# Reordering of the weight-split prologue, early tile steps and the start of the gated FFN across ACT, DVE and PE

A Trainium2 kernel in raw Bass, reviewed for correctness before it was run.

## The reference

~~~python
import numpy as np
import jax
import jax.numpy as jnp
def _softmax(x, axis=-1):
    return jax.nn.softmax(x, axis=axis)
def _gelu(x):
    return jax.nn.gelu(x, approximate=True)
def _silu(x):
    return jax.nn.silu(x)
def _sigmoid(x):
    return jax.nn.sigmoid(x)
def _layernorm(x, axis=-1, eps=1e-05):
    m = jnp.mean(x, axis=axis, keepdims=True)
    v = jnp.var(x, axis=axis, keepdims=True)
    return (x - m) / jnp.sqrt(v + eps)
def _scatter_add(tgt, idx, src, axis=0):
    return tgt.at[idx].add(src)
def _segment_sum(src, seg, n):
    return jax.ops.segment_sum(src, seg, n)
kernel_name = 'mk_adaln_ffn_d2_seqx_r4_9e93fd'
def setup_inputs(seed: int=0):
    np.random.seed(seed)
    _w = jnp.asarray
    def _rec_inputs():
        import jax
        import jax.numpy as jnp
        _rk = jax.random.key(seed)
        x = -0.000125 + 0.9999 * jax.random.normal(jax.random.fold_in(_rk, 1), (32, 64, 1024), jnp.float32)
        _lenS = 64 - jax.random.randint(jax.random.fold_in(_rk, 7), (32,), 0, max(1, 64 // 4) + 1, jnp.int32)
        _lenS2 = 64 - jax.random.randint(jax.random.fold_in(_rk, 8), (32,), 0, max(1, 64 // 4) + 1, jnp.int32)
        cond_128 = 0.0061147 + 1.02565 * jax.random.normal(jax.random.fold_in(_rk, 11), (32, 128), jnp.float32)
        fside_S_0 = -0.022604 + 0.987366 * jax.random.normal(jax.random.fold_in(_rk, 12), (64,), jnp.float32)
        return (x, cond_128, fside_S_0)
    x, cond_128, fside_S_0 = _rec_inputs()
    def _L0_cond_setup():
        import jax, jax.numpy as jnp
        import numpy as np
        K = 8
        T = 1.0
        D_EMBD = 128
        IN_C = 64
        OUT_C = 64
        BS = 32
        H = 1024
        HID = 128
        key = jax.random.key(seed)
        ks = jax.random.split(key, 10)
        s = lambda fan_in: 1.0 / np.sqrt(fan_in)
        return {'x': jax.random.normal(ks[0], (BS, IN_C, H), dtype=jnp.float32), 'embedding': jax.random.normal(ks[1], (BS, D_EMBD), dtype=jnp.float32), 'W0': jax.random.normal(ks[2], (D_EMBD, HID), dtype=jnp.float32) * s(D_EMBD), 'b0': jnp.zeros((HID,), dtype=jnp.float32), 'W1': jax.random.normal(ks[3], (HID, HID), dtype=jnp.float32) * s(HID), 'b1': jnp.zeros((HID,), dtype=jnp.float32), 'W2': jax.random.normal(ks[4], (HID, K), dtype=jnp.float32) * s(HID), 'b2': jnp.zeros((K,), dtype=jnp.float32), 'weight': jax.random.normal(ks[5], (K, OUT_C, IN_C, 1), dtype=jnp.float32) * s(IN_C), 'bias_k': jax.random.normal(ks[6], (K, OUT_C), dtype=jnp.float32) * 0.1}
    _L0_cond_all = _L0_cond_setup()
    _L0_cond_in = {k: v for k, v in _L0_cond_all.items() if k in ('W0', 'b0', 'W1', 'b1', 'W2', 'b2', 'weight', 'bias_k')}
    del _L0_cond_all
    def _L0_ffn_setup():
        import jax, jax.numpy as jnp
        import numpy as np
        B, T, D_IN, D_OUT = (8, 512, 1024, 1024)
        N_LORAS, RANK = (16, 32)
        SCALING = 1.0
        key = jax.random.key(seed)
        ks = jax.random.split(key, 8)
        std = 1.0 / D_IN ** 0.5
        x = jax.random.normal(ks[0], (B, T, D_IN), dtype=jnp.float32)
        idx = jax.random.randint(ks[1], (B,), 0, N_LORAS)
        gate = jax.nn.one_hot(idx, N_LORAS, dtype=jnp.float32)
        kernel = jax.random.normal(ks[2], (D_IN, D_OUT), dtype=jnp.float32) * std
        bias = jnp.zeros((D_OUT,), dtype=jnp.float32)
        lora_A = jax.random.normal(ks[3], (N_LORAS, RANK, D_IN), dtype=jnp.float32) * std
        lora_B = jax.random.normal(ks[4], (N_LORAS, D_OUT, RANK), dtype=jnp.float32) * 0.01
        lora_A_shared = jax.random.normal(ks[5], (RANK, D_IN), dtype=jnp.float32) * std
        lora_B_shared = jax.random.normal(ks[6], (D_OUT, RANK), dtype=jnp.float32) * 0.01
        return {'x': x, 'gate': gate, 'kernel': kernel, 'bias': bias, 'lora_A': lora_A, 'lora_B': lora_B, 'lora_A_shared': lora_A_shared, 'lora_B_shared': lora_B_shared}
    _L0_ffn_all = _L0_ffn_setup()
    _L0_ffn_in = {k: v for k, v in _L0_ffn_all.items() if k in ('gate', 'kernel', 'bias', 'lora_A', 'lora_B', 'lora_A_shared', 'lora_B_shared')}
    del _L0_ffn_all
    def _L1_cond_setup():
        import jax, jax.numpy as jnp
        import numpy as np
        from jax import lax
        N, C_IN, L = (32, 64, 1024)
        C_OUT, K, GROUPS = (64, 9, 4)
        C_DIM, PAD, STRIDE = (128, 4, 1)
        key = jax.random.key(seed)
        k1, k2, k3, k4, k5 = jax.random.split(key, 5)
        x = jax.random.normal(k1, (N, C_IN, L), dtype=jnp.float32)
        c = jax.random.normal(k2, (N, C_DIM), dtype=jnp.float32)
        weight = jax.random.normal(k3, (C_OUT, C_IN // GROUPS, K), dtype=jnp.float32)
        c_weight = jax.random.normal(k4, (C_OUT, C_DIM), dtype=jnp.float32)
        bias = jax.random.normal(k5, (C_OUT,), dtype=jnp.float32)
        return {'x': x, 'c': c, 'weight': weight, 'c_weight': c_weight, 'bias': bias}
    _L1_cond_all = _L1_cond_setup()
    _L1_cond_in = {k: v for k, v in _L1_cond_all.items() if k in ('weight', 'c_weight')}
    del _L1_cond_all
    def _L1_ffn_setup():
        import jax, jax.numpy as jnp
        import numpy as np
        M = 1024
        K = 1024
        def _make_2to4_mask(key, shape):
            scores = jax.random.normal(key, shape)
            g = scores.reshape(shape[0], shape[1] // 4, 4)
            rank = jnp.argsort(jnp.argsort(-jnp.abs(g), axis=-1), axis=-1)
            return (rank < 2).reshape(shape).astype(jnp.float32)
        key = jax.random.key(seed)
        k_x, k_w12, k_b12, k_w3, k_b3, k_m = jax.random.split(key, 6)
        x = jax.random.normal(k_x, (4, 512, K), dtype=jnp.float32)
        w12_dense = jax.random.normal(k_w12, (2 * M, K), dtype=jnp.float32) * (1.0 / np.sqrt(K))
        mask12 = _make_2to4_mask(k_m, (2 * M, K))
        w12 = w12_dense * mask12
        b12 = jax.random.normal(k_b12, (2 * M,), dtype=jnp.float32) * 0.01
        w3 = jax.random.normal(k_w3, (M, M), dtype=jnp.float32) * (1.0 / np.sqrt(M))
        b3 = jax.random.normal(k_b3, (M,), dtype=jnp.float32) * 0.01
        return {'x': x, 'w12': w12, 'b12': b12, 'w3': w3, 'b3': b3}
    _L1_ffn_all = _L1_ffn_setup()
    _L1_ffn_in = {k: v for k, v in _L1_ffn_all.items() if k in ('w12', 'b12', 'w3', 'b3')}
    del _L1_ffn_all
    return {'x': x, 'cond_128': cond_128, 'fside_S_0': fside_S_0, 'L0_cond_W0': _L0_cond_in['W0'], 'L0_cond_b0': _L0_cond_in['b0'], 'L0_cond_W1': _L0_cond_in['W1'], 'L0_cond_b1': _L0_cond_in['b1'], 'L0_cond_W2': _L0_cond_in['W2'], 'L0_cond_b2': _L0_cond_in['b2'], 'L0_cond_weight': _L0_cond_in['weight'], 'L0_cond_bias_k': _L0_cond_in['bias_k'], 'L0_ffn_gate': _L0_ffn_in['gate'], 'L0_ffn_kernel': _L0_ffn_in['kernel'], 'L0_ffn_bias': _L0_ffn_in['bias'], 'L0_ffn_lora_A': _L0_ffn_in['lora_A'], 'L0_ffn_lora_B': _L0_ffn_in['lora_B'], 'L0_ffn_lora_A_shared': _L0_ffn_in['lora_A_shared'], 'L0_ffn_lora_B_shared': _L0_ffn_in['lora_B_shared'], 'L1_cond_weight': _L1_cond_in['weight'], 'L1_cond_c_weight': _L1_cond_in['c_weight'], 'L1_ffn_w12': _L1_ffn_in['w12'], 'L1_ffn_b12': _L1_ffn_in['b12'], 'L1_ffn_w3': _L1_ffn_in['w3'], 'L1_ffn_b3': _L1_ffn_in['b3']}
def reference(x, cond_128, fside_S_0, L0_cond_W0, L0_cond_b0, L0_cond_W1, L0_cond_b1, L0_cond_W2, L0_cond_b2, L0_cond_weight, L0_cond_bias_k, L0_ffn_gate, L0_ffn_kernel, L0_ffn_bias, L0_ffn_lora_A, L0_ffn_lora_B, L0_ffn_lora_A_shared, L0_ffn_lora_B_shared, L1_cond_weight, L1_cond_c_weight, L1_ffn_w12, L1_ffn_b12, L1_ffn_w3, L1_ffn_b3):
    import jax
    import jax.numpy as jnp
    def _L0_cond_ref(x, embedding, W0, b0, W1, b1, W2, b2, weight, bias_k):
        import jax, jax.numpy as jnp
        import numpy as np
        K = 8
        T = 1.0
        D_EMBD = 128
        IN_C = 64
        OUT_C = 64
        BS = 32
        H = 1024
        HID = 128
        h = jax.nn.gelu(embedding @ W0 + b0, approximate=False)
        h = jax.nn.gelu(h @ W1 + b1, approximate=False)
        att = jax.nn.softmax((h @ W2 + b2) / T, axis=-1)
        agg_w = jnp.einsum('bk,koi->boi', att, weight[..., 0])
        agg_b = att @ bias_k
        out = jnp.einsum('boi,bih->boh', agg_w, x) + agg_b[:, :, None]
        return out
    def _L0_ffn_ref(x, gate, kernel, bias, lora_A, lora_B, lora_A_shared, lora_B_shared):
        import jax, jax.numpy as jnp
        import numpy as np
        B, T, D_IN, D_OUT = (8, 512, 1024, 1024)
        N_LORAS, RANK = (16, 32)
        SCALING = 1.0
        base_out = jnp.matmul(x, kernel) + bias
        b = gate.shape[0]
        x_flat = x.reshape(b, -1, x.shape[-1])
        A_eff = jnp.einsum('bn,nri->bri', gate, lora_A)
        B_eff = jnp.einsum('bn,nor->bor', gate, lora_B)
        Ax = jnp.einsum('bri,bti->btr', A_eff, x_flat)
        delta_flat = jnp.einsum('bor,btr->bto', B_eff, Ax)
        Ax_s = jnp.einsum('ri,bti->btr', lora_A_shared, x_flat)
        delta_flat = delta_flat + jnp.einsum('or,btr->bto', lora_B_shared, Ax_s)
        delta = delta_flat.reshape(x.shape[:-1] + (kernel.shape[-1],))
        return base_out + (SCALING * delta).astype(base_out.dtype)
    def _L1_cond_ref(x, c, weight, c_weight, bias):
        import jax, jax.numpy as jnp
        import numpy as np
        from jax import lax
        N, C_IN, L = (32, 64, 1024)
        C_OUT, K, GROUPS = (64, 9, 4)
        C_DIM, PAD, STRIDE = (128, 4, 1)
        out = lax.conv_general_dilated(x, weight, window_strides=(STRIDE,), padding=[(PAD, PAD)], dimension_numbers=('NCH', 'OIH', 'NCH'), feature_group_count=GROUPS)
        ctx = jnp.einsum('nd,od->no', c, c_weight)
        out = out + ctx[:, :, None] + bias[None, :, None]
        return out
    def _L1_ffn_ref(x, w12, b12, w3, b3):
        import jax, jax.numpy as jnp
        import numpy as np
        M = 1024
        K = 1024
        def _make_2to4_mask(key, shape):
            scores = jax.random.normal(key, shape)
            g = scores.reshape(shape[0], shape[1] // 4, 4)
            rank = jnp.argsort(jnp.argsort(-jnp.abs(g), axis=-1), axis=-1)
            return (rank < 2).reshape(shape).astype(jnp.float32)
        x12 = jnp.einsum('bsk,mk->bsm', x, w12) + b12
        x1, x2 = jnp.split(x12, 2, axis=-1)
        x4 = jax.nn.silu(x1) * x2
        return jnp.einsum('bsm,nm->bsn', x4, w3) + b3
    x = x + _L0_ffn_ref(_L0_cond_ref(x, cond_128, L0_cond_W0, L0_cond_b0, L0_cond_W1, L0_cond_b1, L0_cond_W2, L0_cond_b2, L0_cond_weight, L0_cond_bias_k), L0_ffn_gate, L0_ffn_kernel, L0_ffn_bias, L0_ffn_lora_A, L0_ffn_lora_B, L0_ffn_lora_A_shared, L0_ffn_lora_B_shared)
    x = x + _L1_ffn_ref(_L1_cond_ref(x, cond_128, L1_cond_weight, L1_cond_c_weight, fside_S_0), L1_ffn_w12, L1_ffn_b12, L1_ffn_w3, L1_ffn_b3)
    return x
_drawn_inputs = setup_inputs
def setup_inputs(seed=0):
    import zlib
    import numpy as np
    out = dict(_drawn_inputs(seed))
    spreads = {'L0_cond_b0': (0.0, 0.684),
     'L0_cond_b1': (0.0, 0.408),
     'L0_cond_b2': (0.0, 0.386),
     'L0_ffn_bias': (0.0, 0.1)}
    factors = {'L0_ffn_gate': 2.992,
     'L0_ffn_lora_A': 3.154,
     'L0_ffn_lora_B': 3.152,
     'L0_ffn_lora_A_shared': 3.193,
     'L0_ffn_lora_B_shared': 3.174,
     'L1_ffn_b12': 64.0,
     'L1_ffn_b3': 64.0}
    for name, (base, spread) in spreads.items():
        noise = np.random.default_rng([zlib.crc32(name.encode()), seed]).standard_normal(out[name].shape)
        drawn = base * np.exp(spread * noise) if base else spread * noise
        out[name] = jnp.asarray(drawn.astype(out[name].dtype))
    for name, factor in factors.items():
        out[name] = (out[name] * factor).astype(out[name].dtype)
    return out
~~~

## The kernel before

This version passed the check below.

Parts that the change does not touch are left out, as marked.

~~~python
import numpy as np
import concourse.bass as bass
from concourse import mybir
from contextlib import ExitStack
F32 = mybir.dt.float32
F32R = mybir.dt.float32r
ALU = mybir.AluOpType
ACT = mybir.ActivationFunctionType
AX = mybir.AxisListType
P = 128
NB, NC, NL = 32, 64, 1024
ROWS = NB * NC
TILES = ROWS // P
KT = NL // P
HALF = 512
NE, ND = 8, 128
NG, ROWS_G = 8, ROWS // 8
TG = ROWS_G // P
NLORA, RANK = 16, 32
OC = 4
NPART = NC // OC
OCT, R8 = 4, 8
PH, BLK = 8, NL // 8
CG, GRP, TAPS = 16, 4, 9
PAD = TAPS // 2
RB = ROWS // HALF
NJ = NL // P
def layered_kernel(nc, x, cond, fside, c0_w0, c0_b0, c0_w1, c0_b1, c0_w2, c0_b2, c0_weight, c0_bias_k,
# ... lines 29 to 33 left out
    x1_dram = nc.dram_tensor("x1_scratch", [ROWS, NL], F32).ap()
    h_dram = nc.dram_tensor("h_scratch", [NJ, P, ROWS], F32).ap()
    lb_dram = nc.dram_tensor("lora_b_scratch", [NG + 1, 2, RANK, NL], F32).ap()
    bias_dram = nc.dram_tensor("bias_scratch", [2, ROWS], F32).ap()
    ctx = ExitStack()
    with ctx:
        BASE = -(-nc.sbuf_base // 64) * 64
        def at(name, shape, kb, dt=F32):
            return nc.alloc_sbuf_tensor_at(name, shape, dt, offset=BASE + int(kb * 1024))
        def sem(name):
            return ctx.enter_context(nc.semaphore(name))
        wk_hi = at("wk_hi", [P, KT, NL], 0, F32R)
        wk_lo = at("wk_lo", [P, KT, NL], 32, F32R)
        NA = (NG + 1) * RANK
# ... lines 48 to 117 left out
        ps = ctx.enter_context(nc.psum_tensor("ps", [P, 8 * HALF], F32))
# ... lines 119 to 186 left out
        N_RING = 8
        LA_BANKS, LB_BANKS = (4, 5, 6, 7), (4, 5, 7, 6)
        RAW_LBS, RAW_LB = KT, KT + 1
        RAW_LB_IN = {(RAW_LB + c) % 4: 16 * ((RAW_LB + c) // 4) + 64 for c in range(4)}
        LB_FIRST, LB_NEXT = 96, 48
# ... lines 192 to 202 left out
        def _(sp):
# ... lines 204 to 319 left out
            with sp.Fori(0, 3) as i:
                for k in range(2):
                    sp.wait_ge(conv_mm, i * 8 + 4 * k + 4)
                    load_x8(i * 2 + 2 + k, k)
            def store_h(j, rb):
                sp.wait_ge(h_made, j * 4 + rb + 5)
                sp.dma_start(h_dram[ds(j, 1), :, rb * HALF:(rb + 1) * HALF].rearrange("a p r -> (a p) r"),
                             h_s[rb][:, :]).then_inc(h_stored[rb], 16)
            with sp.Fori(0, NJ - 1) as j:
                load_w12(j + 1)
# ... lines 330 to 339 left out
            load_w3(3)
            sp.wait_ge(g2_mm, 4 * NJ + 1)
            sp.wait_ge(h_stored[0], 16 * NJ)
            for t in range(2):
                load_h(t, t)
                load_x1(t, t)
            store_h(NJ - 1, 1)
            load_w3(4)
            load_w3(5)
            sp.wait_ge(g2_mm, 4 * NJ + 2)
            sp.dma_start(b3_s[:, :], b3.partition_broadcast(P)).then_inc(b3_in, 16)
            store_h(NJ - 1, 2)
            load_w3(6)
            load_w3(7)
            store_h(NJ - 1, 3)
            for rb in range(1, RB):
                sp.wait_ge(h_stored[rb], 16 * NJ)
            def store_out(t, s, made, cols=slice(0, NL)):
                sp.wait_ge(out_made, made)
                sp.dma_start(out_rows[ds(t * P, P), cols], res[s][:, cols]).then_inc(out_stored[s], 16)
            with sp.Fori(1, TILES // 2) as i:
                for s in range(2):
                    sp.wait_ge(h_lo_made, i * 2 + s - 1)
# ... lines 363 to 372 left out
        def _(pool):
# ... lines 374 to 386 left out
            for dst, src in ((cw_raw[:, :], c1_c_weight), (w9_raw[:, :, :], c1_weight),
                             (fside_s[:, :], fside.partition_broadcast(NB))):
                pool.dma_start(dst, src).then_inc(small_in, 16)
            def gather_la(g, s):
# ... lines 391 to 407 left out
            for t in range(2):
                pool.wait_ge(x_loaded[t], 16)
                x_plus_bias(t, t)
            with pool.Fori(0, 3) as i:
                for k in range(4):
                    if k in (0, 3):
# ... lines 414 to 436 left out
            for s in range(2):
                residual(s, 16, None)
            with pool.Fori(0, TILES // 2 - 1) as i:
                for s in range(2):
                    residual(s, i * 16 + 32, i * 16 + 16)
        @block.scalar
        def _(act):
            act.sem_inc(c_taken, 8)
            act.sem_inc(silu_made, 1)
            act.dma_start(w0_s[:, :], c0_w0).then_inc(cond_in, 16)
            with nc.allow_non_contiguous_dma(reason="a few columns of small arrays"):
                act.dma_start(b0_s[:, :], c0_b0.rearrange("(p a) -> p a", a=1)).then_inc(cond_in, 16)
                act.dma_start(b1_s[:, :], c0_b1.rearrange("(p a) -> p a", a=1)).then_inc(mlp_in, 16)
                act.dma_start(b2_s[:, :], c0_b2.partition_broadcast(NB)).then_inc(mlp_in, 16)
            act.wait_ge(consts_made, 2)
            act.activation(warm[:, :], ident[:, 0:1], ACT.Gelu)
            def la_hi_part(n):
                act.wait_ge(ring_mm, n + 1)
                act.activation(la_hi[:, 2 * n:2 * n + 2, 0:NG * RANK],
# ... lines 456 to 462 left out
            act.wait_ge(nmax_made, 1)
            act.activation(ex[:, :], lg[:, :], ACT.Exp, bias=nmax[:, :], accum_out=esum[:, :]).then_inc(exp_made, 1)
            def wk_hi_part(k):
                act.wait_ge(raw_in[k % 4], 16 * (k // 4 + 1))
                act.activation(wk_hi[:, k, :].rearrange("p (q b) -> p q b", q=PH),
                               raw[k % 4][:, :].rearrange("p (b q) -> p q b", q=PH), ACT.Copy).then_inc(wk_hi_made, 1)
            act.wait_ge(mix_zeroed, 1)
            act.wait_ge(mix_mm, 4)
            act.activation(mix[NC:, :, NC:].rearrange("p t (c o) -> p t c o", c=4), mix_result(1), ACT.Copy).then_inc(mix_made, 1)
            act.wait_ge(las_mm, 1)
            act.wait_ge(setup_chain, 7)
            act.activation(la_hi[:, :, NG * RANK:], bank(1)[:, 256:512].rearrange("p (k r) -> p k r", r=RANK),
                           ACT.Copy).then_inc(las_hi_made, 1)
            def split_y(t, s, a):
                act.wait_ge(u_mm, t + 1)
                for h in range(2):
                    act.wait_ge(y_taken, t * 2 + h + 1)
                    act.activation(y_hi[s][:, a, 4 * h:4 * h + 4, :].rearrange("p k r -> p (k r)"),
                                   y_f[h][:, :], ACT.Copy).then_inc(y_hi_made, 1)
            wk_hi_part(0)
            split_y(0, 0, 0)
            la_hi_part(0)
            la_hi_part(1)
            split_y(1, 0, 1)
            la_hi_part(2)
            la_hi_part(3)
            for k in range(1, KT):
                wk_hi_part(k)
            with nc.allow_non_contiguous_dma(reason="a few columns of small arrays"):
                act.dma_start(f_bias[:, :], f0_bias.partition_broadcast(P)).then_inc(fbias_in, 16)
                act.dma_start(b12_s[:, :, :], b12.rearrange("(h p j) -> p h j", h=2, j=NJ)).then_inc(b12_in, 16)
            act.wait_ge(lbs_turned, 1)
            act.activation(lbs_c[0][:, :].bitcast(F32R), lbs_t[:, :], ACT.Copy).then_inc(lbs_made, 1)
            act.wait_ge(lbs_stored, 32)
            for n in range(4):
                act.wait_ge(ring_mm, 4 + n + 1)
                act.activation(lb_part(0, n).bitcast(F32R), lb_result(n), ACT.Copy).then_inc(lb_hi_made, 1)
            with act.Fori(0, 3) as i:
                for k in range(2, 6):
                    split_y(i * 4 + k, (k // 2) % 2, k % 2)
            for k in range(2, 4):
                split_y(TILES - 4 + k, 1, k % 2)
            def w12_hi_part(j, s, first=False):
                for half in range(2):
                    act.wait_ge(turned, j * 2 + half + 1)
                    if half == 0 and not first:
                        act.wait_ge(g2_mm, j * 4)
                    act.activation(w12_hi[s][:, half, :, :].rearrange("p q m -> p (q m)"), w_t[half][:, :],
                                   ACT.Copy).then_inc(w_hi_made, 1)
            w12_hi_part(0, 0, True)
            with act.Fori(0, 4) as i:
                for k in range(8):
                    act.wait_ge(c_taken, i * 8 + k + 9)
                    act.activation(c_hi[:, ds(i, 1), :, k * NC:(k + 1) * NC].rearrange("p a q (g o) -> p (a q) g o", g=GRP),
                                   c_f[k % 4][:, :].rearrange("p (g q o) -> p q g o", g=GRP, q=PH),
                                   ACT.Copy).then_inc(c_hi_made, 1)
            def silu(j, rb):
                if rb == 0:
                    act.wait_ge(silu_made, j * 4 + 1)
                    act.activation(b1_j[:, :], b12_s[:, 0, ds(j, 1)], ACT.Copy).then_inc(b1_made, 1)
                    act.wait_ge(b1_made, j + 1)
                act.wait_ge(g1_mm, j * 4 + rb + 1)
                act.wait_ge(h_made, j * 4 + rb + 3)
                act.activation(silu_s[rb % 2][:, :], bank(2 * rb), ACT.Silu, bias=b1_j[:, :]).then_inc(silu_made, 1)
            def w3_hi_part(c):
                half, col = c // 4, (c % 4) * P
                act.wait_ge(turned, W12_USES + c + 1)
                act.activation(w3_hi[half][:, :, col:col + P], w_t[c % 2][:, :].rearrange("p (j n) -> p j n", j=NJ),
                               ACT.Copy).then_inc(w_hi_made, 1)
            act.wait_ge(conv_mm, NB)
            act.wait_ge(b12_in, 16)
            with act.Fori(0, 3) as i:
                for k in range(2):
                    j = i * 2 + k
                    silu(j, 0)
                    w12_hi_part(i * 2 + k + 1, 1 - k)
                    for rb in range(1, RB):
                        silu(j, rb)
            silu(6, 0)
            w12_hi_part(7, 1)
            for rb in range(1, RB):
                silu(6, rb)
            silu(7, 0)
            w3_hi_part(0)
            w3_hi_part(1)
            silu(7, 1)
            w3_hi_part(2)
            w3_hi_part(3)
            def h_hi_part(t, s, loaded):
                act.wait_ge(h_loaded[s], loaded)
                act.wait_ge(o_mm, t * 2 + 2)
# ... lines 554 to 556 left out
            h_hi_part(1, 1, 16)
            act.wait_ge(g2_mm, 4 * NJ + 3)
            for c in range(4, 8):
                w3_hi_part(c)
            silu(7, 3)
            with act.Fori(1, TILES // 2) as i:
                for s in range(2):
                    h_hi_part(i * 2 + s, s, i * 16 + 16)
        @block.vector
        def _(dve):
# ... lines 567 to 571 left out
            dve.sem_inc(x1_made, 2)
            dve.sem_inc(c_lo_made, 4)
            dve.sem_inc(h_made, 4)
            dve.sem_inc(out_made, 4)
# ... lines 576 to 579 left out
            dve.wait_ge(cond_t, 1)
            dve.tensor_copy(emb_t[:, :], bank(0)[:, 0:NB]).then_inc(emb_taken, 1)
            dve.wait_ge(gate_mm, 1)
            dve.tensor_copy(gate_c[:, :], bank(1)[:, 0:NG]).then_inc(gate_taken, 1)
            dve.wait_ge(gate_taken, 1)
            dve.tensor_tensor(gate_e[:, :, :], gate_c[:, :].unsqueeze(2).to_broadcast([P, NG, R8]),
                              m_r[-1][:, :].unsqueeze(1).to_broadcast([P, NG, R8]), ALU.mult).then_inc(gate_made, 1)
            def la_lo_part(n):
                dve.wait_ge(la_hi_made, n + 1)
                dve.tensor_tensor(la_lo[:, 2 * n:2 * n + 2, 0:NG * RANK], bank(LA_BANKS[n]).rearrange("p (a c) -> p a c", a=2),
                                  la_hi[:, 2 * n:2 * n + 2, 0:NG * RANK], ALU.subtract).then_inc(ring_taken, 1)
            def wk_lo_part(k):
                dve.wait_ge(wk_hi_made, k + 1)
                dve.tensor_tensor(wk_lo[:, k, :].rearrange("p (q b) -> p q b", q=PH),
# ... lines 594 to 597 left out
            dve.wait_ge(lg_mm, 1)
            link(dve.tensor_tensor(lg[:, :], bank(0)[0:NB, 128:136], b2_s[:, :], ALU.add))
            dve.reduce_max(nmax[:, :], lg[:, :], AX.X, negate=True).then_inc(nmax_made, 1)
            dve.wait_ge(exp_made, 1)
            link(dve.reciprocal(rsum[:, :], esum[:, :]))
            dve.tensor_scalar(att[:, :, :], ex[:, :].unsqueeze(2).to_broadcast([NB, NE, NPART]), rsum[:, :], None,
                              ALU.mult).then_inc(att_made, 1)
            dve.wait_ge(att_mm, 1)
            dve.tensor_tensor(att_s[:, :, :, :], bank(0)[:, 160:160 + NB].unsqueeze(1).unsqueeze(1).to_broadcast([P, 4, 4, NB]),
                              m_r[2][:, :].rearrange("p (c q) -> p q c", c=4).unsqueeze(3).to_broadcast([P, 4, 4, NB]),
                              ALU.mult).then_inc(att_taken, 1)
            dve.wait_ge(bias_mm, 1)
            dve.tensor_copy(yb_c[:, :], bank(0)[0:NB, 256:256 + NC]).then_inc(bias_made, 1)
            for q in range(4):
                dve.wait_ge(part_mm, q + 1)
# ... lines 613 to 623 left out
            dve.wait_ge(bias_mm, 2)
            dve.tensor_tensor(cb_c[:, :], bank(0)[0:NB, 320:320 + NC], fside_s[:, :], ALU.add).then_inc(bias_made, 1)
            dve.wait_ge(las_hi_made, 1)
            dve.tensor_tensor(la_lo[:, :, NG * RANK:], bank(1)[:, 256:512].rearrange("p (k r) -> p k r", r=RANK),
# ... lines 628 to 632 left out
            last.then_inc(taps_made, 1)
            def take_y(t, s, a, first=False):
                for h in range(2):
                    dve.wait_ge(y_mm, t * 2 + h + 1)
                    if not first:
                        dve.wait_ge(y_lo_made, t * 2 + h - 1)
                    dve.tensor_tensor(y_f[h][:, :].rearrange("p (k r) -> p k r", r=P),
                                      bank(h).rearrange("p (k r) -> p k r", r=P),
                                      y_bias[:, ds(t * P, P)].unsqueeze(1).to_broadcast([P, 4, P]), ALU.add).then_inc(y_taken, 1)
                for h in range(2):
                    dve.wait_ge(y_hi_made, t * 2 + h + 1)
                    dve.tensor_tensor(y_lo[s][:, a, 4 * h:4 * h + 4, :].rearrange("p k r -> p (k r)"),
                                      y_f[h][:, :], y_hi[s][:, a, 4 * h:4 * h + 4, :].rearrange("p k r -> p (k r)"),
                                      ALU.subtract).then_inc(y_lo_made, 1)
            def take_z(g, s, first=False):
                dve.wait_ge(z_mm, g + 1)
                if not first:
                    dve.wait_ge(u_mm, g * 2 + 2)
                z = bank(6)[:, 0:ROWS_G]
                dve.tensor_copy(z_1[s][:, :], z).then_inc(z_hi_made, 1)
                dve.wait_ge(z_hi_made, g + 1)
                for top in (0, 2 * RANK):
                    a, b = slice(top, top + RANK), slice(top + RANK, top + 2 * RANK)
                    dve.tensor_tensor(z_2[s][a, :], z[a, :], z_1[s][a, :], ALU.subtract)
                    last = dve.tensor_copy(z_2[s][b, :], z_1[s][a, :])
                last.then_inc(z_taken, 1)
            def take_x1(t, s):
                dve.wait_ge(u_mm, t + 5)
                dve.wait_ge(xb_made, t + 1)
                dve.tensor_tensor(x1_t[s][:, :], bank(2 + 2 * s, 2), x1_t[s][:, :], ALU.add).then_inc(x1_made, 1)
            wk_lo_part(0)
            dve.wait_ge(bias_loaded, 16)
            take_y(0, 0, 0, True)
            la_lo_part(0)
            la_lo_part(1)
            take_y(1, 0, 1)
            la_lo_part(2)
            la_lo_part(3)
            for k in range(1, KT):
                wk_lo_part(k)
            dve.wait_ge(raw_in[RAW_LBS % 4], 16 * (RAW_LBS // 4 + 1))
            dve.transpose(lbs_t[:, :].rearrange("p (q b o) -> p o q b", b=32, q=PH),
                          raw[RAW_LBS % 4][0:32, :].rearrange("p (o q r) -> p o q r", r=RANK, q=PH)).then_inc(lbs_turned, 1)
            dve.wait_ge(lbs_turned, 1)
            dve.sem_inc(raw_free, 1)
            for c in range(4):
                n = RAW_LB + c
                dve.wait_ge(raw_in[n % 4], RAW_LB_IN[n % 4])
                src = raw[n % 4][:, :].rearrange("p (n q k r) -> p k q n r", n=4, q=PH, k=OCT)
                for k in range(OCT):
                    last = dve.transpose(lb_t[:, k, c], src[:, k])
                last.then_inc(raw_free, 1)
                if c == 0:
                    dve.wait_ge(lbs_made, 1)
                    dve.tensor_tensor(lbs_c[1][:, :].bitcast(F32R), lbs_t[:, :], lbs_c[0][:, :], ALU.subtract).then_inc(lbs_made, 1)
            take_z(0, 0, True)
            for n in range(4):
                dve.wait_ge(lb_hi_made, n + 1)
                dve.tensor_tensor(lb_part(1, n).bitcast(F32R), lb_result(n), lb_part(0, n), ALU.subtract).then_inc(ring_taken, 1)
            take_y(2, 1, 0)
            take_x1(0, 0)
            take_y(3, 1, 1)
            take_x1(1, 1)
            take_z(1, 1, True)
            def take_group(i, k):
                t, g = i * 4 + 2 * k, i * 2 + k
                take_y(t + 2, 1 - k, 0)
                take_x1(t, 0)
                take_y(t + 3, 1 - k, 1)
                take_x1(t + 1, 1)
                take_z(g + 1, 1 - k)
            take_group(0, 1)
            with dve.Fori(1, 3) as i:
                for k in range(2):
                    take_group(i, k)
            take_y(14, 1, 0)
            take_x1(12, 0)
            take_y(15, 1, 1)
            take_x1(13, 1)
            take_z(7, 1)
            take_x1(14, 0)
            take_x1(15, 1)
            def turn(n_in, s, value, half, n_free):
# ... lines 716 to 721 left out
                dve.sem_inc(w_free, 1)
            def turn_w12(j, first=False):
                for half in range(2):
                    turn(j * 2 + half + 1, half, j * 64 + 64, half, None if first else j * 2 + half - 1)
            def w12_lo_part(j, s):
                for half in range(2):
# ... lines 728 to 730 left out
            def turn_w3(c):
                turn(W12_USES + c + 1, c % 2, 64 * (NJ + c // 2 + 1), c % 2, W12_USES + c - 1)
            def w3_lo_part(c):
                half, col = c // 4, (c % 4) * P
                dve.wait_ge(w_hi_made, W12_USES + c + 1)
                dve.tensor_tensor(w3_lo[half][:, :, col:col + P], w_t[c % 2][:, :].rearrange("p (j n) -> p j n", j=NJ),
                                  w3_hi[half][:, :, col:col + P], ALU.subtract).then_inc(w_lo_made, 1)
            turn_w12(0, True)
            w12_lo_part(0, 0)
            for s in range(2):
                dve.wait_ge(x1_stored[s], 16 * TILES // 2)
            def c_lo_part(i, k):
                dve.wait_ge(c_hi_made, i * 8 + k + 1)
                dve.tensor_tensor(c_lo[:, ds(i, 1), :, k * NC:(k + 1) * NC].rearrange("p a q (g o) -> p (a q) g o", g=GRP),
                                  c_f[k % 4][:, :].rearrange("p (g q o) -> p q g o", g=GRP, q=PH),
                                  c_hi[:, ds(i, 1), :, k * NC:(k + 1) * NC].rearrange("p a q (g o) -> p (a q) g o", g=GRP),
                                  ALU.subtract).then_inc(c_lo_made, 1)
            def take_c(i):
                for k in range(8):
                    b = i * 8 + k
                    dve.wait_ge(conv_mm, b + 1)
                    dve.wait_ge(c_lo_made, b + 1)
                    dve.tensor_tensor(c_f[k % 4][:, :].rearrange("p (g q o) -> p g q o", g=GRP, q=PH),
                                      bank(k).rearrange("p (g q o) -> p g q o", g=GRP, q=PH),
                                      c_bias[:, ds(b * NC, NC)].rearrange("p (g o) -> p g o", g=GRP)
                                      .unsqueeze(2).to_broadcast([P, GRP, PH, CG]), ALU.add).then_inc(c_taken, 1)
                    if k:
                        c_lo_part(i, k - 1)
                c_lo_part(i, 7)
            for half in range(2):
                dve.wait_ge(c_bias_loaded[half], 16)
                with dve.Fori(2 * half, 2 * half + 2) as i:
                    take_c(i)
            def hidden(j, rb):
                dve.wait_ge(g2_mm, j * 4 + rb + 5)
                dve.wait_ge(silu_made, j * 4 + rb + 2)
                if not (isinstance(j, int) and j == 0):
                    dve.wait_ge(h_stored[rb], j * 16)
                dve.scalar_tensor_tensor(out=h_s[rb][:, :], in0=bank(2 * rb + 1), scalar=b12_s[:, 1, ds(j, 1)],
                                         in1=silu_s[rb % 2][:, :], op0=ALU.add, op1=ALU.mult).then_inc(h_made, 1)
            dve.wait_ge(b12_in, 16)
            def gate_steps(i):
                for k in range(2):
                    j = i * 2 + k
                    hidden(j, 0)
                    turn_w12(j + 1)
                    hidden(j, 1)
                    w12_lo_part(j + 1, 1 - k)
                    hidden(j, 2)
                    hidden(j, 3)
            gate_steps(0)
            with dve.Fori(1, 3) as i:
                gate_steps(i)
            hidden(6, 0)
            turn_w12(7)
            hidden(6, 1)
            w12_lo_part(7, 1)
            hidden(6, 2)
            hidden(6, 3)
            def h_lo_part(t, s):
                dve.wait_ge(h_hi_made, t + 1)
                dve.tensor_tensor(h_lo[s][:, :, :], h_in[s][:, :, :], h_hi[s][:, :, :], ALU.subtract).then_inc(h_lo_made, 1)
            def take_out(t, s):
# ... lines 794 to 819 left out
            hidden(7, 3)
            with dve.Fori(1, TILES // 2) as i:
                for s in range(2):
                    take_out(i * 2 + s - 2, s)
# ... lines 824 to 827 left out
        def _(pe):
# ... lines 829 to 831 left out
            def mm(o, l, r, start, stop):
                return pe.matmul(o, l, r, start=start, stop=stop)
            def products(o, l_hi, l_lo, r_hi, r_lo, first, last):
                for n, (l, r) in enumerate(((l_hi, r_hi), (l_hi, r_lo), (l_lo, r_hi))):
                    for dst, src in zip(o, r):
                        ins = mm(dst, l, src, first and n == 0, last and n == 2)
                return ins
            def la_result(n):
                dst = bank(LA_BANKS[n])
                for a in range(2):
                    cols = dst[:, a * ROWS_G:(a + 1) * ROWS_G].rearrange("p (g k r) -> p k g r", k=OCT, r=R8)
                    for k in range(OCT):
                        c0 = (2 * n + a) * P
                        last = mm(cols[:, k], la_raw[:, k, c0:c0 + P], gate_e[:, :, :].rearrange("p g r -> p (g r)"),
                                  True, True)
                last.then_inc(ring_mm, 1)
            pe.wait_ge(consts_made, 2)
            pe.wait_ge(cond_in, 48)
            pe.transpose(bank(0)[:, 0:NB], emb_s[:, :], ident[0:NB, 0:NB]).then_inc(cond_t, 1)
            pe.wait_ge(emb_taken, 1)
            mm(bank(0)[:, 64:96], w0_s[:, :], emb_t[:, :], True, True).then_inc(h1_mm, 1)
            pe.wait_ge(consts_made, 4)
            pe.wait_ge(gate_in, 16)
            mm(bank(1)[:, 0:NG], sel[:, :], gate_t[:, :], True, True).then_inc(gate_mm, 1)
            pe.wait_ge(mlp_in, 64)
            pe.wait_ge(h1_act, 1)
            mm(bank(0)[:, 96:128], w1_s[:, :], h1_s[:, :], True, True).then_inc(h2_mm, 1)
            pe.wait_ge(h2_act, 1)
            mm(bank(0)[0:NB, 128:136], h2_s[:, :], w2_s[:, :], True, True).then_inc(lg_mm, 1)
            pe.wait_ge(att_made, 1)
            pe.transpose(bank(0)[:, 160:160 + NB], att[:, :, :].rearrange("b e c -> b (e c)"), ident[0:NB, 0:NB]).then_inc(att_mm, 1)
            pe.wait_ge(att_taken, 1)
            pe.wait_ge(biask_in, 16)
            mm(bank(0)[0:NB, 256:256 + NC], att_s[:, 0, 0, :], biask_s[:, :], True, True).then_inc(bias_mm, 1)
            pe.wait_ge(expert_in, 16)
            for q in range(4):
                mm(bank(4 + q)[:, 0:OC * NC], att_s[:, q, :, :].rearrange("p c b -> p (c b)"), expert[:, :],
                   True, True).then_inc(part_mm, 1)
            for q in range(4):
                pe.wait_ge(part_taken, q + 1)
# ... lines 872 to 878 left out
            pe.transpose(bank(1)[:, 64:128], cw_raw[:, :], ident[0:NC, 0:NC])
            for k in range(KT):
                last = pe.transpose(bank(1)[:, 256 + k * RANK:256 + (k + 1) * RANK], las_raw[:, k * P:(k + 1) * P],
                                    ident[0:RANK, 0:RANK])
            last.then_inc(las_mm, 1)
            pe.wait_ge(setup_chain, 7)
            mm(bank(0)[0:NB, 320:320 + NC], emb_t[:, :], cw_t[:, :], True, True).then_inc(bias_mm, 1)
            pe.wait_ge(wpad_made, 1)
            for half in range(2):
# ... lines 888 to 892 left out
            def lb_results():
                for n in range(4):
# ... lines 895 to 898 left out
                    for odd in range(2):
                        src = lb_t[:, 2 * (n // 2) + odd, 2 * (n % 2):2 * (n % 2) + 2].rearrange("p c q b -> p (c q b)")
                        last = mm(dst[64 * odd:64 * odd + 64, :], gate_e[:, :, :].rearrange("p g r -> p (g r)"), src,
                                  True, True)
                    last.then_inc(ring_mm, 1)
            def y_tile(t, slot, loaded, first=False):
                pe.wait_ge(x_loaded[slot], loaded)
                for h in range(2):
                    if not first:
                        pe.wait_ge(y_taken, t * 2 + h - 1)
                    for k in range(4):
                        c0 = (4 * h + k) * P
                        last = mm(bank(h)[:, k * P:(k + 1) * P], x_in[slot][:, c0:c0 + P],
                                  mix[:, ds(t, 1), :].rearrange("p a r -> p (a r)"), True, True)
                    last.then_inc(y_mm, 1)
            def z_group(g, s, first=False):
                pe.wait_ge(la_gathered, g + 1)
                pe.wait_ge(y_lo_made, g * 4 + 4)
                if not first:
                    pe.wait_ge(z_taken, g)
                dst = bank(6)[:, 0:ROWS_G]
                for k in range(KT):
                    mm(dst, la_g[s][:, k, :], y_hi[s][:, :, k, :], k == 0, False)
                    last = mm(dst, la_g[s][:, k, :], y_lo[s][:, :, k, :], False, k == KT - 1)
                last.then_inc(z_mm, 1)
            def u_tile(t, s, a, lb_value, first=False):
                pe.wait_ge(y_lo_made, t * 2 + 2)
                pe.wait_ge(x1_made, t + 1)
                dst = [bank(2 + 2 * a), bank(3 + 2 * a)]
                for k in range(KT):
                    if first:
                        pe.wait_ge(wk_lo_made, k + 1)
                    products(dst, y_hi[s][:, a, k, :], y_lo[s][:, a, k, :],
                             [wk_hi[:, k, 0:HALF], wk_hi[:, k, HALF:]], [wk_lo[:, k, 0:HALF], wk_lo[:, k, HALF:]],
                             k == 0, False)
                if lb_value is not None:
                    pe.wait_ge(lb_loaded[s], lb_value)
                return dst
            def u_lora(dst, t, s, a, g):
                pe.wait_ge(z_taken, g + 1)
                rows = slice(a * P, (a + 1) * P)
                for z, b in ((z_1, lb_1), (z_2, lb_2)):
                    for half in range(2):
                        last = mm(dst[half], z[s][:, rows], b[s][:, half * HALF:(half + 1) * HALF], False, b is lb_2)
                last.then_inc(u_mm, 1)
            pe.wait_ge(mix_made, 2)
            pe.wait_ge(bias_made, 2)
            pe.wait_ge(las_lo_made, 1)
            y_tile(0, 0, 16, True)
            y_tile(1, 1, 16)
            pe.wait_ge(la_in, 16 * OCT)
            for n in range(4):
                la_result(n)
            pe.wait_ge(taps_made, 1)
            dst = u_tile(0, 0, 0, None, True)
            y_tile(2, 2, 16)
            pe.wait_ge(ring_taken, 4)
            z_group(0, 0, True)
            lb_results()
            pe.wait_ge(ring_taken, N_RING - 2)
            dst1 = u_tile(1, 0, 1, None)
            pe.wait_ge(lb_loaded[0], LB_FIRST)
            u_lora(dst, 0, 0, 0, 0)
            y_tile(3, 3, 16)
            u_lora(dst1, 1, 0, 1, 0)
            pe.wait_ge(ring_taken, N_RING)
            z_group(1, 1)
            def group(i, k):
                t, g = i * 4 + 2 * k, i * 2 + k
                y_tile(t + 2, (2 * k + 2) % 4, i * 16 + (16 if k == 0 else 32))
                u_lora(u_tile(t, k, 0, i * LB_NEXT + LB_FIRST), t, k, 0, g)
                y_tile(t + 3, (2 * k + 3) % 4, i * 16 + (16 if k == 0 else 32))
                u_lora(u_tile(t + 1, k, 1, None), t + 1, k, 1, g)
                z_group(g + 1, 1 - k)
            group(0, 1)
            with pe.Fori(1, 3) as i:
                for k in range(2):
                    group(i, k)
            y_tile(14, 2, 64)
            u_lora(u_tile(12, 0, 0, LB_FIRST + 3 * LB_NEXT), 12, 0, 0, 6)
            y_tile(15, 3, 64)
            u_lora(u_tile(13, 0, 1, None), 13, 0, 1, 6)
            z_group(7, 1)
            u_lora(u_tile(14, 1, 0, LB_FIRST + 3 * LB_NEXT), 14, 1, 0, 7)
            u_lora(u_tile(15, 1, 1, None), 15, 1, 1, 7)
            pe.wait_ge(pads_made, 2)
            def convolve(i, first=False):
                for k in range(8):
                    if first and k in (2, 4):
                        pe.wait_ge(x1_made, TILES + k // 2)
                    if k % 4 == 0:
                        pe.wait_ge(x8_loaded[k // 4], i * 128 + 128)
                    pe.wait_ge(c_taken, i * 8 + k + 1)
                    for g in range(GRP):
                        src, dst = x8[k // 4][:, (k % 4) * GRP + g, :], bank(k)[:, g * P:(g + 1) * P]
                        mm(dst, src[:, 0:BLK], taps[:, g, 0, :], True, False)
                        last = mm(dst, src[:, 1:BLK + 1], taps[:, g, 1, :], False, True)
                    last.then_inc(conv_mm, 1)
            pe.wait_ge(y_taken, 2 * TILES)
            convolve(0, True)
            with pe.Fori(1, 4) as i:
                convolve(i)
            def gate_step(j, s):
                pe.wait_ge(w_lo_made, j * 2 + 2)
                for rb in range(RB):
                    pe.wait_ge(h_made, j * 4 + rb + 1)
                    for half, done in ((0, g1_mm), (1, g2_mm)):
                        for q in range(PH):
                            last = products([bank(2 * rb + half)], w12_hi[s][:, half, q, :], w12_lo[s][:, half, q, :],
                                            [c_hi[:, rb, q, :]], [c_lo[:, rb, q, :]], q == 0, q == PH - 1)
                        last.then_inc(done, 1)
            pe.wait_ge(c_lo_made, NB + 4)
            pe.wait_ge(c_taken, NB + 8)
            with pe.Fori(0, NJ // 2) as i:
                for k in range(2):
                    gate_step(i * 2 + k, k)
            def out_tile(t, s, first=False):
                pe.wait_ge(h_lo_made, t + 1)
                pe.wait_ge(out_made, t * 2 + 2)
                for half in range(2):
                    if first:
                        pe.wait_ge(w_lo_made, W12_USES + 4 * (half + 1))
                    for j in range(NJ):
                        last = products([bank(2 * s + half)], h_hi[s][:, j, :], h_lo[s][:, j, :],
                                        [w3_hi[half][:, j, :]], [w3_lo[half][:, j, :]], j == 0, j == NJ - 1)
                    last.then_inc(o_mm, 1)
            pe.wait_ge(h_made, 4 + 4 * (NJ - 1) + 2)
            out_tile(0, 0, True)
            out_tile(1, 1)
            with pe.Fori(1, TILES // 2) as i:
                for s in range(2):
                    out_tile(i * 2 + s, s)
_INS = ['x', 'cond_128', 'fside_S_0', 'L0_cond_W0', 'L0_cond_b0', 'L0_cond_W1', 'L0_cond_b1', 'L0_cond_W2', 'L0_cond_b2',
        'L0_cond_weight', 'L0_cond_bias_k', 'L0_ffn_gate', 'L0_ffn_kernel', 'L0_ffn_bias', 'L0_ffn_lora_A',
        'L0_ffn_lora_B', 'L0_ffn_lora_A_shared', 'L0_ffn_lora_B_shared', 'L1_cond_weight', 'L1_cond_c_weight',
        'L1_ffn_w12', 'L1_ffn_b12', 'L1_ffn_w3', 'L1_ffn_b3']
def kernel(**inputs):
    import concourse.bacc as bacc
    from concourse.bass_utils import run_bass_kernel_spmd
    nc = bacc.Bacc("TRN2", target_bir_lowering=False, num_devices=1)
    arrays, args = {}, []
    for name in _INS:
        a = np.ascontiguousarray(inputs[name])
        arrays[f"in_{name}"] = a
        args.append(nc.dram_tensor(f"in_{name}", a.shape, mybir.dt.from_np(a.dtype), kind="ExternalInput").ap())
    out = nc.dram_tensor("out", (NB, NC, NL), F32, kind="ExternalOutput").ap()
# ... lines 1045 to 1048 left out
~~~

## The change

The change aims to shorten TensorE stalls at two phase boundaries. In the prologue ACT and DVE interleave the hi/lo splits of `wk` with those of the LoRA A result, so the first `u_tile` gets its weight chunks sooner, and `y_tile(3)` moves ahead of the wait for the LoRA B load. At the start of the second FFN the wait for all of the convolution output becomes one wait per row block, so gate matmuls on early blocks overlap the last takes. ACT and DVE get explicit waits on `c_lo_made` in place of the order they used to inherit from PE.

~~~diff
--- before.py
+++ after.py
@@ -480,14 +480,15 @@
                     act.activation(y_hi[s][:, a, 4 * h:4 * h + 4, :].rearrange("p k r -> p (k r)"),
                                    y_f[h][:, :], ACT.Copy).then_inc(y_hi_made, 1)
             wk_hi_part(0)
             split_y(0, 0, 0)
-            la_hi_part(0)
-            la_hi_part(1)
+            for k in range(3):
+                wk_hi_part(k + 1)
+                la_hi_part(k)
+            la_hi_part(3)
+            wk_hi_part(4)
             split_y(1, 0, 1)
-            la_hi_part(2)
-            la_hi_part(3)
-            for k in range(1, KT):
+            for k in range(5, KT):
                 wk_hi_part(k)
             with nc.allow_non_contiguous_dma(reason="a few columns of small arrays"):
                 act.dma_start(f_bias[:, :], f0_bias.partition_broadcast(P)).then_inc(fbias_in, 16)
                 act.dma_start(b12_s[:, :, :], b12.rearrange("(h p j) -> p h j", h=2, j=NJ)).then_inc(b12_in, 16)
@@ -528,8 +529,9 @@
                 half, col = c // 4, (c % 4) * P
                 act.wait_ge(turned, W12_USES + c + 1)
                 act.activation(w3_hi[half][:, :, col:col + P], w_t[c % 2][:, :].rearrange("p (j n) -> p j n", j=NJ),
                                ACT.Copy).then_inc(w_hi_made, 1)
+            act.wait_ge(c_lo_made, NB + 4)
             act.wait_ge(conv_mm, NB)
             act.wait_ge(b12_in, 16)
             with act.Fori(0, 3) as i:
                 for k in range(2):
@@ -662,14 +664,15 @@
                 dve.tensor_tensor(x1_t[s][:, :], bank(2 + 2 * s, 2), x1_t[s][:, :], ALU.add).then_inc(x1_made, 1)
             wk_lo_part(0)
             dve.wait_ge(bias_loaded, 16)
             take_y(0, 0, 0, True)
-            la_lo_part(0)
-            la_lo_part(1)
+            for k in range(3):
+                wk_lo_part(k + 1)
+                la_lo_part(k)
+            la_lo_part(3)
+            wk_lo_part(4)
             take_y(1, 0, 1)
-            la_lo_part(2)
-            la_lo_part(3)
-            for k in range(1, KT):
+            for k in range(5, KT):
                 wk_lo_part(k)
             dve.wait_ge(raw_in[RAW_LBS % 4], 16 * (RAW_LBS // 4 + 1))
             dve.transpose(lbs_t[:, :].rearrange("p (q b o) -> p o q b", b=32, q=PH),
                           raw[RAW_LBS % 4][0:32, :].rearrange("p (o q r) -> p o q r", r=RANK, q=PH)).then_inc(lbs_turned, 1)
@@ -689,10 +692,10 @@
             for n in range(4):
                 dve.wait_ge(lb_hi_made, n + 1)
                 dve.tensor_tensor(lb_part(1, n).bitcast(F32R), lb_result(n), lb_part(0, n), ALU.subtract).then_inc(ring_taken, 1)
             take_y(2, 1, 0)
+            take_y(3, 1, 1)
             take_x1(0, 0)
-            take_y(3, 1, 1)
             take_x1(1, 1)
             take_z(1, 1, True)
             def take_group(i, k):
                 t, g = i * 4 + 2 * k, i * 2 + k
@@ -768,8 +771,9 @@
                     dve.wait_ge(h_stored[rb], j * 16)
                 dve.scalar_tensor_tensor(out=h_s[rb][:, :], in0=bank(2 * rb + 1), scalar=b12_s[:, 1, ds(j, 1)],
                                          in1=silu_s[rb % 2][:, :], op0=ALU.add, op1=ALU.mult).then_inc(h_made, 1)
             dve.wait_ge(b12_in, 16)
+            dve.wait_ge(c_lo_made, NB + 4)
             def gate_steps(i):
                 for k in range(2):
                     j = i * 2 + k
                     hidden(j, 0)
@@ -956,11 +960,11 @@
             z_group(0, 0, True)
             lb_results()
             pe.wait_ge(ring_taken, N_RING - 2)
             dst1 = u_tile(1, 0, 1, None)
+            y_tile(3, 3, 16)
             pe.wait_ge(lb_loaded[0], LB_FIRST)
             u_lora(dst, 0, 0, 0, 0)
-            y_tile(3, 3, 16)
             u_lora(dst1, 1, 0, 1, 0)
             pe.wait_ge(ring_taken, N_RING)
             z_group(1, 1)
             def group(i, k):
@@ -997,20 +1001,23 @@
             pe.wait_ge(y_taken, 2 * TILES)
             convolve(0, True)
             with pe.Fori(1, 4) as i:
                 convolve(i)
-            def gate_step(j, s):
+            def gate_step(j, s, first=False):
                 pe.wait_ge(w_lo_made, j * 2 + 2)
                 for rb in range(RB):
+                    if first:
+                        pe.wait_ge(c_lo_made, 8 * (rb + 1) + 4)
+                        pe.wait_ge(c_taken, NB - 8 + 2 * (rb + 1) + 8)
                     pe.wait_ge(h_made, j * 4 + rb + 1)
                     for half, done in ((0, g1_mm), (1, g2_mm)):
                         for q in range(PH):
                             last = products([bank(2 * rb + half)], w12_hi[s][:, half, q, :], w12_lo[s][:, half, q, :],
                                             [c_hi[:, rb, q, :]], [c_lo[:, rb, q, :]], q == 0, q == PH - 1)
                         last.then_inc(done, 1)
-            pe.wait_ge(c_lo_made, NB + 4)
-            pe.wait_ge(c_taken, NB + 8)
-            with pe.Fori(0, NJ // 2) as i:
+            gate_step(0, 0, True)
+            gate_step(1, 1)
+            with pe.Fori(1, NJ // 2) as i:
                 for k in range(2):
                     gate_step(i * 2 + k, k)
             def out_tile(t, s, first=False):
                 pe.wait_ge(h_lo_made, t + 1)
~~~

## The check

The check is the build for the chip, then a run in the instruction-level simulator with its race detector on. The run must end, and the outputs must be finite and agree with the reference within bounds. The ways it can end:

A. it passes
B. a data race: two accesses to the same memory (SBUF, PSUM or DRAM) that nothing orders, a PSUM bank conflict among them
C. a semaphore race: a wait that different increments can meet, or an increment or clear that is not ordered with a wait and can change what the wait sees
D. deadlock or hang: instructions wait on each other for ever, whether the build finds the cycle, the simulator stops, or the run times out
E. NaN or inf turns up in an output or on the way
F. wrong values: finite, but they differ from the reference by more than the check allows
G. a read of memory that was never written or still holds another tile's data, or an access out of bounds
H. the build refuses the kernel: no space, an operand or instruction that the hardware rules do not allow, or a check of the builder such as low-precision accumulation
I. the chip stops the program with an error

## The review, before the run

**Gate start, PE.** This edit removes a full barrier, so it carries the most visible risk.
- `c_lo_made` starts at 4 and gains one per batch. `pe.wait_ge(c_lo_made, 8 * (rb + 1) + 4)` gives 12, 20, 28 and 36, which is exactly the end of trip `i = rb`. That trip fills `c_hi[:, rb]` and `c_lo[:, rb]`.
- `c_hi` is covered transitively, because `c_lo_part` waits for `c_hi_made`.
- ACT and DVE may still be writing slice 3 while PE reads slices 0 to 2. Those bytes are disjoint.
- PSUM: row block `rb` writes banks `2*rb` and `2*rb+1`. The last reader of bank k is `take_c(3)`, which leaves `c_taken` at 8+24+k+1. For k = 2rb+1 that is 34+2rb, and `NB - 8 + 2*(rb+1) + 8` is the same number. DVE may still read later banks, but never the one being written.
- All convolution matmuls precede this code on PE.
- Steps 0 and 1 are peeled and the loop runs from 1 to 4, so all eight steps remain with alternating slots.

**Gate start, ACT and DVE.** `silu_s`, `h_s` or `b1_j` might share bytes with `c_f`. The old order reached these engines through `g1_mm` and `g2_mm`. The new `act.wait_ge(c_lo_made, NB + 4)` and its DVE twin restore it: 4+32 = 36 is reached by DVE's own earlier instructions. ACT has already issued all 32 `c_hi` copies, so neither wait can block for ever. `w12_hi_part(1, …)` and `turn_w12(1)` come after these waits.

**Prologue order.** Both engines follow the same sequence: wk1, la0, wk2, la1, wk3, la2, la3, wk4, y1, wk5 to wk7.
- `la_hi_part(n)` needs `ring_mm`. None of this waits for wk1.
- Chunks 1 to 3 are first uses of their raw slots. Chunk 4 reuses slot 0 after `wk_lo_part(0)`, and `raw_in[0]` must reach 32. Chunk 8 cannot arrive before chunk 4 is consumed.
- `u_tile(0)` may now run beside the LoRA A splits and `take_y(1)`. It uses banks 2 and 3, they use 4 to 7 and 0 to 1.
- `y_tile(2)` wants `y_taken` 3 and 4, which come from `take_y(1)`. Its own waits need `y_tile(1)` and `split_y(1)`, and the chunks and LoRA A parts now ahead of it do not wait for `y_tile(2)`, so there is no cycle.

**`y_tile(3)` moved up.**
- It waits for `y_taken` 5 and 6 from `take_y(2)`. That sits after the LB lo parts, whose `lb_results` PE has already issued.
- `take_y(3)` needs `y_mm` 7 and 8, now issued before `u_lora(0)`, so placing it before `take_x1(0)` is consistent.
- `split_y(3)` needs `u_mm` 4. The `t + 5` in `take_x1` implies that 4 is the starting value.
- `z_group(1)` still gets `y_lo_made` 8 and `ring_taken` 8. Had only the DVE swap been made, it would have deadlocked; both halves moved.
- Accumulation stays open in banks 2 to 5 while `y_tile(3)` starts groups in banks 0 and 1. The Trainium skill's PSUM page makes the clear of written bits per bank, so the partial sums survive.
- `u_tile(2)` waits for `x1_made` 3, which `take_x1(0)` still delivers.

**Numerics.** Operands, products and the order within each accumulation are unchanged.

**Least trusted.** The hidden SBUF layout and the SP prologue. Chunks 1 to 3 of `wk_hi` and `wk_lo` are now written without first waiting for all of `la_result`. If `la_raw` shared those bytes, or SP used `raw_free` as a proxy for the LoRA A stage, a race would appear. No visible line shows such an overlap: `wk_hi` and `wk_lo` have plain ranges at 0 and 32 KiB, and chunk 0 was already written before that stage.

Chances: A 0.70, B 0.14, C 0.03, D 0.06, E 0.01, F 0.03, G 0.02, H 0.01, I 0.00.

Forecast: A

## The result

The version passed the check.

## An earlier try

An earlier version of this change failed with a data race:

~~~text
RaceCondition: Single-core race (core 0)
WRITE(h_s0_147) without proper synchronization with prior op READ(c_f2_137) which is DVE instruction #245, but this WRITE is only synchronized with DVE instructions through #244.
Prior Instruction I-2064 : DVE TensorTensor out=[dt.float32r@c_lo_132_set:R[DVE_tmp_2071][[16384, 128], [512, 8], [1, 64]]] in=[dt.float32@c_f2_137_set:[[512, 128], [16, 8], [128, 4], [1, 16]], dt.float32r@c_hi_131_set:R[DVE_tmp_2069][[16384, 128], [512, 8], [1, 64]]] op=AluOpType.subtract  update:S[c_lo_made]++1
Current Instruction I-2088 : DVE TensorScalarPtr wait:S[silu_made]>=2 out=[dt.float32@h_s0_147_set:[[512, 128], [1, 512]]] in=[dt.float32@ps_set+512:[[4096, 128], [1, 512]], dt.float32@b12_s_81_set+8:[[16, 128], [1, 1]], dt.float32@silu_s0_145_set:[[512, 128], [1, 512]]] op0=AluOpType.add reverse0=False op1=AluOpType.mult reverse1=False apply_transpose=False is_tensor_scalar_addr=False is_scalar_tensor_tensor=True is_tensor_tensor_scan=False negate_second_output=False  update:S[h_made]++1
~~~

From that version to this one:

~~~diff
--- before.py
+++ after.py
@@ -524,18 +524,19 @@
                     act.wait_ge(b1_made, j + 1)
                 act.wait_ge(g1_mm, j * 4 + rb + 1)
                 act.wait_ge(h_made, j * 4 + rb + 3)
                 act.activation(silu_s[rb % 2][:, :], bank(2 * rb), ACT.Silu, bias=b1_j[:, :]).then_inc(silu_made, 1)
             def w3_hi_part(c):
                 half, col = c // 4, (c % 4) * P
                 act.wait_ge(turned, W12_USES + c + 1)
                 act.activation(w3_hi[half][:, :, col:col + P], w_t[c % 2][:, :].rearrange("p (j n) -> p j n", j=NJ),
                                ACT.Copy).then_inc(w_hi_made, 1)
+            act.wait_ge(c_lo_made, NB + 4)
             act.wait_ge(conv_mm, NB)
             act.wait_ge(b12_in, 16)
             with act.Fori(0, 3) as i:
                 for k in range(2):
                     j = i * 2 + k
                     silu(j, 0)
                     w12_hi_part(i * 2 + k + 1, 1 - k)
                     for rb in range(1, RB):
                         silu(j, rb)
@@ -765,18 +766,19 @@
                     take_c(i)
             def hidden(j, rb):
                 dve.wait_ge(g2_mm, j * 4 + rb + 5)
                 dve.wait_ge(silu_made, j * 4 + rb + 2)
                 if not (isinstance(j, int) and j == 0):
                     dve.wait_ge(h_stored[rb], j * 16)
                 dve.scalar_tensor_tensor(out=h_s[rb][:, :], in0=bank(2 * rb + 1), scalar=b12_s[:, 1, ds(j, 1)],
                                          in1=silu_s[rb % 2][:, :], op0=ALU.add, op1=ALU.mult).then_inc(h_made, 1)
             dve.wait_ge(b12_in, 16)
+            dve.wait_ge(c_lo_made, NB + 4)
             def gate_steps(i):
                 for k in range(2):
                     j = i * 2 + k
                     hidden(j, 0)
                     turn_w12(j + 1)
                     hidden(j, 1)
                     w12_lo_part(j + 1, 1 - k)
                     hidden(j, 2)
                     hidden(j, 3)
~~~

## Which parts matter

Each of these was run through the same check:

- the change without its part at lines 532 to 532 (from `act.wait_ge(conv_mm, NB)`) of the kernel before: passed the check
- the change without its part at lines 772 to 772 (from `def gate_steps(i):`) of the kernel before: passed the check
- the change without its part at lines 1001 to 1012 (from `def gate_step(j, s):`) of the kernel before: passed the check

## Why

The riskiest place is the gate start. Before the change, PE waited for `c_lo_made` at `NB + 4` and `c_taken` at `NB + 8` ahead of any gate matmul, so everything ordered after `g1_mm` or `g2_mm` was also ordered after the whole convolution output.

**PE against the late takes.**
- `pe.wait_ge(c_lo_made, 8 * (rb + 1) + 4)` asks for 12, 20, 28 and 36. The semaphore starts at 4 and gains 8 per trip of `take_c`, so each value marks the end of trip `i = rb`.
- Banks `2*rb` and `2*rb+1` are last read by the takes `k = 2*rb` and `k = 2*rb+1` of the last trip. Those leave `c_taken` at 34, 36, 38 and 40, which are the values PE waits for.
- A bound two lower would let PE write a bank DVE still reads (not run).

**ACT and DVE against their own tail.** The earlier try had per-block PE waits without the two new `c_lo_made` waits, and it raced. The tool shows that `h_s0` shares bytes with `c_f2`: `hidden` wrote `h_s[0]` with nothing ordering it after a `c_lo_part` read of `c_f[2]`. Both ran on DVE, so the detector did not take program order on one engine as enough.

The count fits the message. In `take_c`, `dve.wait_ge(c_lo_made, b + 1)` reaches only 32 at b = 31, which leaves the splits of batches 28 to 31 unwaited on DVE. The racing write waited for `silu_made` at 2. ACT issues that Silu after `act.wait_ge(c_taken, i * 8 + k + 9)` has seen 40, the take of k = 7 in the last trip. The next DVE instruction in code order is `c_lo_part(i, 6)`, which reads `c_f[2]`. That matches "only synchronized with DVE instructions through #244" against #245.

**Either wait alone passed the check.** The change passed without the ACT wait, and it passed without the DVE wait.
- With only the DVE wait, DVE sees 36 before any `hidden`.
- With only the ACT wait, the first Silu follows 36, and `hidden` waits for that Silu through `dve.wait_ge(silu_made, j * 4 + rb + 2)`.
- Without both, in the earlier try, it races.
- Neither wait can hang. ACT's 32 `c_hi` copies precede its wait in code order, and DVE's 32 splits precede its own.

With PE's old barrier kept and both waits added, the version also passed.

**Prologue.** ACT and DVE take the chunks in one order: wk1, la0, wk2, la1, wk3, la2, la3, wk4, y1, then wk5 to wk7. The index waits `wk_hi_made` and `la_hi_made` therefore still count the right chunk. `u_tile(0)` writes banks 2 and 3. The LoRA A results sit in banks 4 to 7, and `u_tile(1)` enters 4 and 5 only after `pe.wait_ge(ring_taken, N_RING - 2)`.

**`y_tile(3)`.** It writes banks 0 and 1 after `y_taken` 5 and 6 from `take_y(2)`. The open sums stay in banks 2 to 5, and the Trainium skill's PSUM page limits a first matmul's clear to its own bank.

**Not settled.** No run leaves out the prologue edit or the `y_tile(3)` move, so those rest on the pass and on reading the code. The ACT run shows no separate need for the ACT wait, but does not fully settle whether `silu_s` or `b1_j` overlaps `c_f`: reads of `c_f` up to the last take were ordered before the first Silu without that wait, so an overlap with only those reads would not show.

## On a chip

The earlier race was between two DVE instructions, a read followed by an overlapping write; the Trainium skill's VectorE page measures stale data for a same-engine read after a write without a semaphore, and nothing shown measures the write-after-read case on a chip. Whether the reordering shortens the stalls on hardware is also open: nothing shown gives a time.

## The review in hindsight

The forecast was right. The deciding step was "`silu_s`, `h_s` or `b1_j` might share bytes with `c_f`", followed by the remark that the new waits restore the order once inherited from `g1_mm` and `g2_mm`. The earlier try confirms the overlap for `h_s` and `c_f`. The review treated the two waits as a pair; the runs show that the check passes with either alone. For the ACT wait, `dve.wait_ge(silu_made, j * 4 + rb + 2)` in `hidden` would have shown that it also orders the write of `h_s`.

One step is wrong: "Had only the DVE swap been made, it would have deadlocked". With PE's old order, `u_lora(0)` comes before `y_tile(3)`, and its visible waits are `lb_loaded` and `z_taken`. Neither depends on `take_x1(0)`. `y_tile(3)` then waits for `x_loaded[3]` at 16 and for `y_taken` 5 and 6 from `take_y(2)`, which precedes `take_y(3)` on DVE. By the visible waits that half alone would run on (not run).

## What to carry to other kernels

When a full barrier on one engine is split into finer waits, list what the other engines inherited from it, including the order between two instructions of one engine whose buffers share bytes. Here that lost order was a race in the detector even though both accesses were on DVE. In the runs, one explicit wait for the final count of `c_lo_made`, either on DVE before `hidden` or on ACT before the first Silu, was enough to pass the check. For any such wait, check that every writer of the shared bytes, on every engine, is ordered after it.
